# A change to a kernel

A Trainium2 kernel in raw Bass. Each change is traced through the code before it is run; then its result is given, and at the end why.

## The inputs

From the reference program:

~~~python
kernel_name = 'mk_prb_d1_jaxref_r4_92fa31'
~~~

The reference program's inputs, by name, type and shape:

~~~text
L0_attn_x: float32 [2, 1024, 512]
L0_attn_Wq: float32 [512, 512]
L0_attn_Wk: float32 [512, 512]
L0_attn_Wv: float32 [512, 512]
L0_attn_Wo: float32 [512, 512]
L0_ffn_router_weight: float32 [8, 512]
L0_ffn_e_score_correction_bias: float32 [8]
L0_ffn_gate_w: float32 [8, 352, 512]
L0_ffn_up_w: float32 [8, 352, 512]
L0_ffn_down_w: float32 [8, 512, 352]
L0_ffn_shared_gate_w: float32 [704, 512]
L0_ffn_shared_up_w: float32 [704, 512]
L0_ffn_shared_down_w: float32 [512, 704]
~~~

## The kernel

This version passes the check below. Parts that the changes do not touch are left out, as marked.

~~~python
# ... lines 1 to 5 stand in the diff
BF16 = mybir.dt.bfloat16
I32 = mybir.dt.int32
ALU = mybir.AluOpType
ACT = mybir.ActivationFunctionType
AX = mybir.AxisListType
B, S, D = 2, 1024, 512
T = B * S
H, DK = 16, 32
P = 128
NT = T // P
KC = D // P
TBW = 512
NTB = T // TBW
E, F = 8, 352
NSH = 2
NST = (2 * T + E * (P - 1)) // P
NSLOT = NST * P
FCH = [(0, 128), (128, 128), (256, 96)]
NORM_SLOTS, YS = 4, 4
FIRST_AT = [1, 8]
ROW_SLOTS, GS = 8, 4
EPS = 1e-5
ORDER = [half * (D // P) + n for n in range(D // P) for half in range(2)]
# ... lines 29 to 34 stand in the diff
MASKED = -1e30
def wait(eng, sem, value):
    if not (isinstance(value, int) and value <= 0):
        eng.wait_ge(sem, value)
def pipeline(eng, count, unroll, stages, back=0):
    deepest = max(lag for lag, _ in stages)
    first = max(1, -(-(deepest + back) // unroll))
    last = count // unroll
    def step(i, c):
        for lag, stage in stages:
            turn, at = divmod(c - lag, unroll)
            if isinstance(i, int):
                if 0 <= unroll * (i + turn) + at < count:
                    stage(i + turn, at)
            else:
                stage(i + turn, at)
    for i in range(min(first, last)):
        for c in range(unroll):
            step(i, c)
    if last > first:
        with eng.Fori(first, last) as i:
            for c in range(unroll):
                step(i, c)
    for c in range(count - unroll * last + deepest):
        step(last + c // unroll, c % unroll)
def moe_attention_kernel(nc, x, wqk, wv, wo, router, bias, gate, up, down, sgate, sup, sdown, out):
    qk_hi = nc.dram_tensor("qk_hi", [2 * D, T], F32, kind="Internal").ap()
    qk_lo = nc.dram_tensor("qk_lo", [2 * D, T], F32, kind="Internal").ap()
    v_dram = nc.dram_tensor("v_rows", [P, NT, H, 2 * DK], F32, kind="Internal").ap()
# ... lines 64 to 70 stand in the diff
        slot_of = ctx.enter_context(nc.sbuf_tensor("slot_of", [P, NT, 2], I32))
        entry = ctx.enter_context(nc.sbuf_tensor("entry", [P, NT, 2, 2], F32))
        slot_table = ctx.enter_context(nc.sbuf_tensor("slot_table", [P, NST, 2], F32))
        expert_of = ctx.enter_context(nc.sbuf_tensor("expert_of", [P, NST], I32))
        work = ctx.enter_context(nc.sbuf_tensor("work", [P, NT, D], F32))
        r_hi = ctx.enter_context(nc.sbuf_tensor("r_hi", [P, KC, E], F32R))
        r_lo = ctx.enter_context(nc.sbuf_tensor("r_lo", [P, KC, E], F32R))
        def counters(name, n):
            return [ctx.enter_context(nc.semaphore(f"{name}{k}")) for k in range(n)]
        w_loaded = counters("w_loaded", W_SLOTS)
        head_loaded = counters("head_loaded", HEAD_SLOTS)
# ... lines 82 to 84 left out
        qk_stored = counters("qk_stored", 2)
        (xt_stored,) = counters("xt_stored", 1)
        y_stored = counters("y_stored", YS)
        (experts_ready,) = counters("experts_ready", 1)
# ... lines 89 to 103 stand in the diff
                    blocks_ctx.enter_context(nc.sbuf_tensor(f"xt{n}", [P, 2, KC, TBW], F32R))
# ... lines 105 to 110 stand in the diff
                project_phase(nc, wqk, r_hi, r_lo, bias, xt, w_raw, w_loaded, ident, chosen, weight,
# ... lines 112 to 127 stand in the diff
    def sbuf(name, shape, dt=F32):
        return ctx.enter_context(nc.sbuf_tensor(name, shape, dt))
    def psum(name, shape):
        return ctx.enter_context(nc.psum_tensor(name, shape, F32))
# ... lines 132 to 137 stand in the diff
    c, (h, b) = g % HEAD_SLOTS, head_of(g)
    cols = slice(b * S, (b + 1) * S)
    for n, (q_src, k_src) in enumerate(((qk_hi, qk_hi), (qk_hi, qk_lo), (qk_lo, qk_hi))):
        at = slice(n * DK, (n + 1) * DK)
        eng.dma_start(qs[at, c, :].bitcast(F32), q_src[h * DK:(h + 1) * DK, cols]
                      ).then_inc(head_loaded[c], 16)
        eng.dma_start(ks[at, c, :].bitcast(F32), k_src[D + h * DK:D + (h + 1) * DK, cols]
                      ).then_inc(head_loaded[c], 16)
def wait_head_stored(eng, g, qk_stored):
    h, n = head_of(g)[0], len(qk_stored)
    for chunk in (h * DK // P, (D + h * DK) // P):
        at = ORDER.index(chunk)
        eng.wait_ge(qk_stored[at % n], 32 * (at // n + 1))
def row_numbers(slot_table, j):
    return bass.IndirectOffsetOnAxis(slot_table[:, j, 0:1].bitcast(I32), 0)
def load_expert(eng, e, gate, up, down, gu_sb, d_sb, expert_loaded):
# ... lines 154 to 157 left out
    at = len(FCH) * e
    eng.dma_start(d_sb[:, at:at + 2, :], down[e, 0:2 * P, :].rearrange("(k p) d -> p k d", p=P)
                  ).then_inc(loaded, 16)
    eng.dma_start(d_sb[0:FCH[-1][1], at + 2, :], down[e, 2 * P:F, :]).then_inc(loaded, 16)
def norm_phase(nc, x, wv, wqk, xt, w_raw, w_loaded, ident, v_dram, xn_dram, out, work, v_stored,
               xn_stored, zeros_stored, router, r_hi, r_lo, passed):
    with ExitStack() as ctx:
        sbuf, psum, sem = allocator(nc, ctx)
        U = NORM_SLOTS
# ... lines 167 to 205 left out
        with nc.Block() as block:
            @block.sync
            def _(sp):
                def load(i, c):
# ... lines 210 to 245 left out
            def _(dve):
# ... lines 247 to 259 left out
                def invert(i, c):
                    t = U * i + c
                    wait(dve, std_ready, t + 1)
                    nc.vector.reciprocal(rstd[:, c:c + 1], std[:, c:c + 1]).then_inc(rstd_ready, 1)
# ... lines 264 to 271 left out
                def lo(i, c):
# ... lines 273 to 299 left out
            def _(act):
# ... lines 301 to 311 left out
                def hi(i, c):
# ... lines 313 to 351 left out
def project_phase(nc, wqk, r_hi, r_lo, bias, xt, w_raw, w_loaded, ident, chosen, weight, earlier_of,
                  count_of, shared_w, sgate, sup, sdown, qk_hi, qk_lo, qs, ks, head_loaded, work,
                  norm_stored, zeros_stored, qk_stored, xt_dram, xt_stored, slot_table, slots_dram):
    with ExitStack() as ctx:
        sbuf, psum, sem = allocator(nc, ctx)
        U = 2
        CH = 2 * D // P
        w_hi = sbuf("w_hi", [P, U, KC, P], F32R)
        w_lo = sbuf("w_lo", [P, U, KC, P], F32R)
# ... lines 361 to 406 left out
        with nc.Block() as block:
# ... lines 408 to 481 left out
            def _(pe):
# ... lines 483 to 497 left out
                def multiply(i, c):
# ... lines 499 to 532 left out
            def _(pool):
# ... lines 534 to 585 left out
                hi, lo = shared_w[2]
                for n, part in ((2, (slice(0, P), slice(0, 2))), (3, (slice(0, w), slice(2, 3)))):
                    at = (*part, slice(0, D))
# ... lines 589 to 593 left out
            def _(dve):
# ... lines 595 to 599 left out
                def evacuate(i, c):
# ... lines 601 to 603 left out
                    for n in range(NTB):
                        cols = slice(n * TBW, (n + 1) * TBW)
                        wait(dve, q_hi_ready, NTB * t + n + 1)
                        nc.vector.tensor_tensor(stage_lo[:, c, cols], ps_q[n][:, :],
                                                stage_hi[:, c, cols].bitcast(F32),
                                                ALU.subtract).then_inc(q_lo_ready, 1)
# ... lines 610 to 631 left out
                pipeline(dve, CH, U, [(0, split), (1, evacuate), (0, weigh), (0, take_ranks)],
                         back=CH)
def fill_counts(cost, total, first, last, each):
    low, high = 0.0, 10000.0
    for _ in range(60):
        mid = (low + high) / 2
        if sum(max(0.0, mid - cost[c]) / each for c in range(first, last)) < total:
            low = mid
# ... lines 640 to 642 left out
    for c in range(first, last):
        want += max(0.0, high - cost[c]) / each
        counts[c] = min(total, round(want)) - done
# ... lines 646 to 659 stand in the diff
              (1, 0), (1, 6), (1, 1), (1, 5), (1, 2), (1, 7), (1, 3), (1, 4)]
    PIECES = [(t, k0, min(TBW, P * (t + 1) - k0)) for t, k0 in (
        (6, 0), (5, 0), (6, TBW), (7, 0), (7, TBW), (2, 0), (4, 0), (3, 0), (1, 0), (0, 0),
        (4, TBW), (5, TBW))]
    AHEAD = 2 * NB
# ... lines 665 to 674 stand in the diff
    DIAGONAL = [n for n, (qb, kt) in enumerate(BLOCKS) if kt >= 4 * qb]
    def span(n):
        qb, kt = BLOCKS[n]
# ... lines 678 to 681 left out
    NF = len(FCH)
    UNITS = NSH * NTB
    GROUP = 3 * KC
    UP_END = [2 * GROUP * (k + 1) for k in range(NF)]
# ... lines 686 to 700 left out
    def step_of(unit, m):
        return next(s for s in range(ALL) if FILLED[s + 1] > PER_UNIT * unit + m)
# ... lines 703 to 708 left out
    HIDDEN_AT, HIDDEN_HI_AT, HIDDEN_LO_AT = [chunks_at(2 * GROUP, lag) for lag in (1, 2, 3)]
    ADD_AT = {}
    for n in range(4 * UNITS):
# ... lines 712 to 717 stand in the diff
    BASE_AT = {0: 0, **{s + 4: unit + 1 for s, unit in STORE_AT.items() if unit + 1 < UNITS}}
    RAW_AT = {NB: 0, **{s + 2: ks[0] + 1 for s, ks in SPLIT_AT.items() if ks[0] + 1 < NF}}
    DOWN_RAW_AT = {2 * NB + 4 * k: k for k in range(NF)}
    TABLE_AT = STEPS // 2
    with ExitStack() as ctx:
        sbuf, psum, sem = allocator(nc, ctx)
# ... lines 724 to 728 left out
        row_stage = sbuf("row_stage", [QT, HS, P], F32R)
        NP, NPH, NPL = 4, 6, 5
        NM = 2
        prob = sbuf("prob", [P, NP, TBW])
# ... lines 733 to 740 stand in the diff
        d_raw = sbuf("d_raw", [P, NF, D])
        tanh = sbuf("tanh", [P, TBW])
        gated = sbuf("gated", [P, TBW])
        hid = sbuf("hid", [P, TBW])
# ... lines 745 to 755 left out
        before = sbuf("before", [P, NT, E])
# ... lines 757 to 776 left out
        lo_dve = sem("lo_dve")
# ... lines 778 to 788 stand in the diff
        gated_ready = sem("gated_ready")
# ... lines 790 to 801 left out
        d_lo_ready = sem("d_lo_ready")
# ... lines 803 to 808 stand in the diff
                    if 0 <= s - lag < STEPS:
                        stage(s - lag)
        with nc.Block() as block:
            @block.sync
            def _(sp):
# ... lines 814 to 818 left out
                def load_values(g):
                    c, (h, b) = g % V_SLOTS, head_of(g)
                    wait(sp, pv_done, NB * (g - V_SLOTS + 1))
                    sp.dma_start(vs[:, c, :, 0:2 * DK].bitcast(F32),
                                 v_dram[:, b * QT:(b + 1) * QT, h, :]).then_inc(values_loaded[c], 16)
                def place_output(s):
                    if s % NB not in ENDS:
                        return
                    g, half = s // NB, BLOCKS[s % NB][0]
                    (h, b), n = head_of(g), g % QUAD
                    at = slice(n * DK, (n + 1) * DK)
                    if g == 0 and half == 0:
                        for stored in qk_stored:
# ... lines 832 to 855 stand in the diff
                                 ).then_inc(xt_loaded, 16)
# ... lines 857 to 870 left out
                def load_gate_up(k):
                    f0, w = FCH[k]
                    wait(sp, gu_lo_ready, 2 * k)
                    for n, src in enumerate((sgate, sup)):
                        sp.dma_start(gu_raw[:, n, :, 0:w], src[1, :, :, f0:f0 + w]
                                     ).then_inc(gu_raw_loaded, 16)
# ... lines 877 to 882 stand in the diff
                    if s < V_SLOTS:
                        load_values(s)
                    if s % NB == NB // 2 and V_SLOTS <= s // NB - 1 < HEADS:
# ... lines 886 to 893 stand in the diff
                        store_acc(STORE_AT[s])
# ... lines 895 to 905 left out
                sp.wait_ge(acc_stored, 64 * UNITS)
                sp.wait_ge(table_loaded, 16)
            @block.gpsimd
            def _(pool):
# ... lines 910 to 1034 left out
                def lo(s):
# ... lines 1036 to 1050 left out
            def _(act):
# ... lines 1052 to 1076 left out
                def hi(s):
# ... lines 1078 to 1080 left out
                    nc.scalar.activation(prob_hi[:, s % NPH, 0:w], prob[:, s % NP, 0:w],
                                         ACT.Copy).then_inc(hi_ready, 1)
                def copy_o(s):
                    if s % NB not in ENDS:
# ... lines 1085 to 1091 stand in the diff
                    for n in TANH_AT.get(s, ()):
                        w = FCH[n % NF][1]
# ... lines 1094 to 1097 left out
                def hidden_hi(s):
                    for n in HIDDEN_HI_AT.get(s, ()):
                        w = FCH[n % NF][1]
                        act.wait_ge(hid_ready, n + 1)
# ... lines 1102 to 1107 stand in the diff
                        act.wait_ge(up_done, NF * LAST + k + 1)
                        act.wait_ge(gu_raw_loaded, 32 * (k + 1))
                        for n, w_hi in enumerate((sg_hi, su_hi)):
                            nc.scalar.activation(w_hi[:, :, f0:f0 + w], gu_raw[:, n, :, 0:w],
                                                 ACT.Copy).then_inc(gu_hi_ready, 1)
                    for k in DOWN_SPLIT_AT.get(s, ()):
                        f0, w = FCH[k]
                        act.wait_ge(y_done, 4 * (LAST + 1))
                        act.wait_ge(d_raw_loaded, 16 * (k + 1))
                        nc.scalar.activation(sd_hi[0:w, k, :], d_raw[0:w, k, :],
                                             ACT.Copy).then_inc(d_hi_ready, 1)
                for s in range(ALL):
                    for lag, stage in ((COPY, copy_o), (EXP, exp), (ROW + 1, row), (HI, hi),
                                       (ROW + 6, load_row)):
                        if 0 <= s - lag < STEPS:
                            stage(s - lag)
# ... lines 1124 to 1129 stand in the diff
                    g, c = s // NB, s // NB % HS
                    t, k0, w = PIECES[s % NB]
# ... lines 1132 to 1136 left out
                    if k0 + w == P * (t + 1):
                        nc.vector.tensor_tensor_reduce(
                            ps_m[s % NM][:, 0:w], ps_m[s % NM][:, 0:w], causal[:, TBW - w:], 1.0, MASKED,
                            ALU.add, ALU.max, maxima[:, c, t:t + 1]).then_inc(m_read, 1)
# ... lines 1141 to 1148 left out
                def lo(s):
# ... lines 1150 to 1153 left out
                    dve.wait_ge(hi_ready, s + 1)
                    wait(dve, pv_done, s - NPL + 1)
# ... lines 1156 to 1180 stand in the diff
                        dve.wait_ge(tanh_ready, n + 1)
                        wait(dve, hid_ready, n)
                        nc.vector.scalar_tensor_tensor(gated[0:w, :], tanh[0:w, :], 1.0,
                                                       ps_f[0][0:w, :], ALU.add,
                                                       ALU.mult).then_inc(gated_ready, 1)
                def hidden(s):
                    for n in HIDDEN_AT.get(s, ()):
                        w = FCH[n % NF][1]
                        dve.wait_ge(up_done, n + 1)
                        dve.wait_ge(gated_ready, n + 1)
                        wait(dve, hid_lo_ready, n)
                        nc.vector.scalar_tensor_tensor(hid[0:w, :], gated[0:w, :], 0.5,
                                                       ps_f[1][0:w, :], ALU.mult,
                                                       ALU.mult).then_inc(hid_ready, 1)
                def hidden_lo(s):
                    for n in HIDDEN_LO_AT.get(s, ()):
                        w = FCH[n % NF][1]
                        dve.wait_ge(hid_hi_ready, n + 1)
                        nc.vector.tensor_tensor(hid_lo[0:w, n % NF, :], hid[0:w, :],
                                                hid_hi[0:w, n % NF, :].bitcast(F32),
                                                ALU.subtract).then_inc(hid_lo_ready, 1)
                def add(s):
                    for n in ADD_AT.get(s, ()):
                        unit, q = divmod(n, 4)
                        dve.wait_ge(y_done, n + 1)
# ... lines 1206 to 1211 stand in the diff
                        for n, (w_hi, w_lo) in enumerate(((sg_hi, sg_lo), (su_hi, su_lo))):
                            dve.wait_ge(gu_hi_ready, 2 * k + n + 1)
                            nc.vector.tensor_tensor(w_lo[:, :, f0:f0 + w], gu_raw[:, n, :, 0:w],
                                                    w_hi[:, :, f0:f0 + w].bitcast(F32),
                                                    ALU.subtract).then_inc(gu_lo_ready, 1)
                    for k in DOWN_SPLIT_AT.get(s - 1, ()):
                        f0, w = FCH[k]
                        dve.wait_ge(d_hi_ready, k + 1)
                        nc.vector.tensor_tensor(sd_lo[0:w, k, :], d_raw[0:w, k, :],
                                                sd_hi[0:w, k, :].bitcast(F32),
                                                ALU.subtract).then_inc(d_lo_ready, 1)
                for s in range(ALL):
                    gate(s)
# ... lines 1225 to 1235 stand in the diff
                    g, c = s // NB, s // NB % HS
                    t, k0, w = PIECES[s % NB]
                    if s % NB == 0:
                        pe.wait_ge(head_loaded[c], 96 * (g // HS + 1))
# ... lines 1240 to 1243 left out
                def turn_row(s):
# ... lines 1245 to 1249 left out
                    nc.tensor.transpose(ps_row[0:QT, :], maxima[:, c, 0:QT],
                                        ident[:, :]).then_inc(row_turned, 1)
# ... lines 1252 to 1288 left out
                def gate_or_up(unit, m):
                    k, r = divmod(m, 2 * GROUP)
                    part, j = divmod(r, GROUP)
# ... lines 1292 to 1302 left out
                    w_hi, w_lo = ((sg_hi, sg_lo), (su_hi, su_lo))[part]
# ... lines 1304 to 1309 left out
                def down(unit, m):
# ... lines 1311 to 1318 left out
                    if term == 0 and k == 0:
                        if unit == LAST + 1 and q == 0:
                            pe.wait_ge(d_lo_ready, NF)
                        if q < 2:
                            pe.wait_ge((gated_ready, hid_ready)[q], NF * (unit + 1))
                        else:
                            pe.wait_ge(y_added, 4 * unit + q - 1)
                    if term == 0 and q == 0:
                        pe.wait_ge(hid_lo_ready, NF * unit + k + 1)
# ... lines 1328 to 1341 left out
                for s in range(ALL):
# ... lines 1343 to 1347 left out
                    if 0 <= s - VALUE < STEPS:
                        value(s - VALUE)
                    if not starts:
                        shared(s)
# ... lines 1352 to 1388 stand in the diff
                    sp.dma_start(out[bass.ds(t * P, P), :], y_tile[:, c, :]).then_inc(y_stored[c], 16)
                def first_experts(i, c):
                    t = U * i + c
# ... lines 1392 to 1398 stand in the diff
                    pool.wait_ge(lo_ready, j + 1)
                    pool.sem_inc(passed, 1)
                    nc.gpsimd.indirect_dma_start(
                        attended[:, j, :], None, xn_dram,
                        row_numbers(slot_table, j)).then_inc(gathered[j], 16)
            @block.scalar
            def _(act):
# ... lines 1406 to 1419 stand in the diff
                    t = U * i + c
                    wait(dve, hi_ready, t + 1)
# ... lines 1422 to 1441 stand in the diff
                    t = U * i + c
                    wait(pe, lo_ready, t + 1)
# ... lines 1444 to 1458 stand in the diff
        U = ROW_SLOTS
        R = GS
        NF = len(FCH)
# ... lines 1462 to 1467 left out
        units = work[:, 3 * R:4 * R, :].rearrange("p a d -> p (a d)")
# ... lines 1469 to 1476 stand in the diff
        ps_h = psum("ps_ht", [P, NF, P])
        ps_y = [psum(f"ps_ry{n}", [P, D]) for n in range(2)]
# ... lines 1479 to 1495 left out
        with nc.Block() as block:
# ... lines 1497 to 1505 left out
            def _(pool):
                def gather(j):
                    pool.wait_ge(x_turned, j - R + 1)
                    pool.sem_inc(passed, 1)
                    nc.gpsimd.indirect_dma_start(
                        xg[:, j % R, :], None, xn_dram,
                        row_numbers(slot_table, j)).then_inc(gathered[j % R], 16)
# ... lines 1513 to 1529 left out
            def _(act):
# ... lines 1531 to 1554 left out
                pipeline(act, NST, U, [(0, turn_x), (0, first_chunks), (1, gate_unit), (0, last_chunk)],
                         back=R)
# ... lines 1557 to 1598 left out
            def _(pe):
# ... lines 1600 to 1627 left out
                def down(i, c):
# ... lines 1629 to 1640 left out
def kernel(L0_attn_x, L0_attn_Wq, L0_attn_Wk, L0_attn_Wv, L0_attn_Wo, L0_ffn_router_weight,
# ... lines 1642 to 1654 left out
    a = {k: np.asarray(v) for k, v in dict(
# ... lines 1656 to 1658 left out
        sd=L0_ffn_shared_down_w).items()}
# ... lines 1660 to 1681 left out
~~~

## The check

Each version is built for the chip and then run in the instruction-level simulator with its race detector on. The run must end, and the outputs must be finite and agree with the reference within bounds. A version can fail by a data race, a semaphore race, a deadlock, NaN or inf, wrong values, a read of memory that it has not written, or a refusal by the build. The simulator fills memory that was never written with NaN and refuses most reads of bytes that still belong to an earlier tile.

## Change 1, to the kernel above

~~~diff
--- before.py
+++ after.py
@@ -1,5 +1,6 @@
 import concourse.bass as bass
 from concourse import mybir
+from collections import namedtuple
 from contextlib import ExitStack
 F32 = mybir.dt.float32
 F32R = mybir.dt.float32r
@@ -29,6 +30,7 @@
 HEAD_SLOTS = 4
 V_SLOTS = 2
 QUAD = P // DK
+QT = S // P
 W_SLOTS = 4
 ROUTE_SCALE = 2.5
 SCALE = DK ** -0.5
@@ -64,7 +66,8 @@
     row_dram = nc.dram_tensor("max_rows", [2 * H, S], F32, kind="Internal").ap()
     xn_dram = nc.dram_tensor("xn_rows", [T + P, D], F32, kind="Internal").ap()
     slots_dram = nc.dram_tensor("slots", [NSLOT, 2], F32, kind="Internal").ap()
-    den_dram = nc.dram_tensor("sums", [2 * B * H, TBW], F32, kind="Internal").ap()
+    sums_dram, inv_dram = [nc.dram_tensor(name, [2 * B * H // QUAD, QUAD * TBW], F32, kind="Internal").ap()
+                           for name in ("sums", "inverses")]
     xt_dram = nc.dram_tensor("xt_blocks", [NTB, P, 2, KC, TBW], F32, kind="Internal").ap()
     with ExitStack() as ctx:
         ident = ctx.enter_context(nc.sbuf_tensor("ident", [P, P], F32))
@@ -89,15 +92,32 @@
         gathered = counters("gathered", GS)
         expert_loaded = counters("expert_loaded", len(FIRST_AT))
         (passed,) = counters("passed", 1)
+        o_placed = counters("o_placed", 2)
+        sums_saved, sums_loaded, inverted, inv_saved, inv_spread, o_summed, o_ready = [
+            counters(name, 1)[0] for name in (
+                "sums_saved", "sums_loaded", "inverted", "inv_saved", "inv_spread", "o_summed", "o_ready")]
+        finish_ctx = ctx.enter_context(ExitStack())
+        split_at = nc.sbuf_base
+        shared_w = [tuple(ctx.enter_context(nc.sbuf_tensor(name + part, [P, KC, F], F32R))
+                          for part in ("_hi", "_lo")) for name in ("sg", "su")]
+        split_end = nc.sbuf_base
+        wo_hi, wo_lo = [nc.alloc_sbuf_tensor_at(f"wo{part}", [P, KC, D], F32R,
+                                                offset=split_at + n * KC * D * 4)
+                        for n, part in enumerate(("_hi", "_lo"))]
+        out_hi = nc.alloc_sbuf_tensor_at("a_hi", [P, 2, KC, P], F32R, offset=split_at + 2 * KC * D * 4)
+        rw_hi, rw_lo = [nc.alloc_sbuf_tensor_at(f"rw{part}", [P, KC, 2 * F], F32R,
+                                                offset=split_at + n * 2 * KC * F * 4)
+                        for n, part in enumerate(("_hi", "_lo"))]
+        assert 2 * KC * D * 4 + 2 * KC * P * 4 <= split_end - split_at == 4 * KC * F * 4
         with ExitStack() as shared_ctx:
-            shared_w = [tuple(shared_ctx.enter_context(nc.sbuf_tensor(name + part, shape, F32R))
-                              for part in ("_hi", "_lo"))
-                        for name, shape in (("sg", [P, KC, F]), ("su", [P, KC, F]),
-                                            ("sd", [P, len(FCH), D]))]
+            shared_w.append(tuple(
+                shared_ctx.enter_context(nc.sbuf_tensor("sd" + part, [P, len(FCH), D], F32R))
+                for part in ("_hi", "_lo")))
             chosen, weight, earlier_of = [
                 shared_ctx.enter_context(nc.sbuf_tensor(name, [P, NT, E], F32))
                 for name in ("chosen", "weight", "earlier_of")]
             count_of = shared_ctx.enter_context(nc.sbuf_tensor("count_of", [P, 1, E], F32))
+            wo_raw = nc.alloc_sbuf_tensor_at("wo_raw", [P, KC, D], F32, offset=nc.sbuf_base)
             first_block = shared_ctx.enter_context(nc.sbuf_tensor("xt0", [P, 2, KC, TBW], F32R))
             with nc.sbuf_tensor("w_raw", [P, W_SLOTS, KC, P], F32) as w_raw, ExitStack() as blocks_ctx:
                 xt = [first_block] + [
@@ -105,6 +125,10 @@
                     for n in range(1, NTB)]
                 norm_phase(nc, x, wv, wqk, xt, w_raw, w_loaded, ident, v_dram, xn_dram, out, work,
                            v_stored, xn_stored, zeros_stored, router, r_hi, r_lo, passed)
+                second_half = Half(*[finish_ctx.enter_context(
+                    nc.sbuf_tensor(name, shape, F32, side="right"))
+                    for name, shape in (("o_low1", [P, 4, P]), ("o_inv1", [P, 4, P]),
+                                        ("sums1", [P, QUAD * TBW // P]))])
                 qs, ks = [shared_ctx.enter_context(
                     nc.sbuf_tensor(name, [P, HEAD_SLOTS, S], F32R, side="right"))
                     for name in ("qs", "ks")]
@@ -112,16 +136,22 @@
                               earlier_of, count_of, shared_w, sgate, sup, sdown, qk_hi, qk_lo, qs,
                               ks, head_loaded, work, v_stored + xn_stored, zeros_stored, qk_stored,
                               xt_dram, xt_stored, slot_table, slots_dram)
-            attend_phase(nc, x, ident, qk_hi, qk_lo, qs, ks, head_loaded, v_dram, row_dram, den_dram, xt_dram,
-                         first_block, shared_w, sgate, sup, sdown, chosen, weight, earlier_of,
+            halves = [Half(*[shared_ctx.enter_context(nc.sbuf_tensor(name, shape, F32))
+                             for name, shape in (("o_low0", [P, 4, P]), ("o_inv0", [P, 4, P]),
+                                                 ("sums0", [P, QUAD * TBW // P]))]), second_half]
+            finish = Finish(nc, work, halves, sums_dram, inv_dram, o_placed, sums_saved, sums_loaded,
+                            inverted, inv_saved, inv_spread, o_summed, o_ready)
+            attend_phase(nc, x, ident, qk_hi, qk_lo, qs, ks, head_loaded, v_dram, row_dram, sums_dram, halves, finish, xt_dram,
+                         first_block, wo, wo_raw, wo_hi, wo_lo, shared_w, sgate, sup, sdown, chosen, weight, earlier_of,
                          count_of, slot_of, entry, slot_table, expert_of, slots_dram, out, work,
                          qk_stored, xt_stored)
         with nc.sbuf_tensor("gu_sb", [P, E * KC, 2 * F], F32) as gu_sb, \
                 nc.sbuf_tensor("d_sb", [P, E * len(FCH), D], F32) as d_sb, \
                 nc.sbuf_tensor("y_tile", [P, YS, D], F32) as y_tile:
-            out_phase(nc, wo, gate, up, down, ident, work, gu_sb, d_sb, out, y_tile, y_stored,
+            out_phase(nc, finish, wo_hi, wo_lo, out_hi, gate, up, down, ident, work, gu_sb, d_sb, out, y_tile, y_stored,
                       slot_table, xn_dram, gathered, passed, expert_loaded)
-            routed_phase(nc, gate, up, down, ident, gu_sb, d_sb, slot_table, expert_of, xn_dram,
+            finish_ctx.close()
+            routed_phase(nc, gate, up, down, ident, rw_hi, rw_lo, gu_sb, d_sb, slot_table, expert_of, xn_dram,
                          work, out, y_stored, gathered, passed, expert_loaded,
                          experts_ready)
 def allocator(nc, ctx):
@@ -132,6 +162,48 @@
     def sem(name):
         return ctx.enter_context(nc.semaphore(name))
     return sbuf, psum, sem
+Half = namedtuple("Half", "low inverse sums")
+class Finish:
+    def __init__(self, nc, attended, halves, sums_dram, inv_dram, o_placed, sums_saved, sums_loaded,
+                 inverted, inv_saved, inv_spread, o_summed, o_ready):
+        self.nc, self.halves, self.sums_dram, self.inv_dram = nc, halves, sums_dram, inv_dram
+        self.attended = attended.rearrange("p t (k q) -> p t k q", k=KC)
+        self.o_placed, self.sums_saved, self.sums_loaded = o_placed, sums_saved, sums_loaded
+        self.inverted, self.inv_saved, self.inv_spread = inverted, inv_saved, inv_spread
+        self.o_summed, self.o_ready = o_summed, o_ready
+    def place_of(self, k):
+        (h, b), half = head_of(k // 2 * QUAD), k % 2
+        return self.attended[:, b * QT + 4 * half:b * QT + 4 * half + 4, h // QUAD, :]
+    def load_sums(self, sp, k):
+        sp.wait_ge(self.sums_saved, 16 * (2 * QUAD * (k // 2 + 1) - 1 + k % 2))
+        sp.dma_start(self.halves[k % 2].sums[:, :],
+                     self.sums_dram[k:k + 1, :].rearrange("a (p n) -> (a p) n", p=P)
+                     ).then_inc(self.sums_loaded, 16)
+    def invert(self, dve, k):
+        dve.wait_ge(self.sums_loaded, 16 * (k + 1))
+        sums = self.halves[k % 2].sums
+        self.nc.vector.reciprocal(sums[:, :], sums[:, :]).then_inc(self.inverted, 1)
+    def save_inverses(self, sp, k):
+        sp.wait_ge(self.inverted, k + 1)
+        sp.dma_start(self.inv_dram[k:k + 1, :].rearrange("a (p n) -> (a p) n", p=P),
+                     self.halves[k % 2].sums[:, :]).then_inc(self.inv_saved, 16)
+    def spread_inverses(self, sp, k):
+        sp.wait_ge(self.inv_saved, 16 * (k + 1))
+        for n in range(QUAD):
+            sp.dma_start(self.halves[k % 2].inverse[n * DK:(n + 1) * DK].rearrange("p a q -> p (a q)"),
+                         self.inv_dram[k:k + 1, n * TBW:(n + 1) * TBW].broadcast_to([DK, TBW])
+                         ).then_inc(self.inv_spread, 16)
+    def sum_outputs(self, dve, k):
+        dve.wait_ge(self.o_placed[k % 2], 32 * QUAD * (k // 2 + 1))
+        of = self.place_of(k)
+        self.nc.vector.tensor_tensor(of, of, self.halves[k % 2].low[:, :, :], ALU.add
+                                     ).then_inc(self.o_summed, 1)
+    def normalize(self, dve, k):
+        dve.wait_ge(self.o_summed, k + 1)
+        dve.wait_ge(self.inv_spread, 16 * QUAD * (k + 1))
+        of = self.place_of(k)
+        self.nc.vector.tensor_tensor(of, of, self.halves[k % 2].inverse[:, :, :], ALU.mult
+                                     ).then_inc(self.o_ready, 1)
 def head_of(g):
     return QUAD * (g // (QUAD * B)) + g % QUAD, g // QUAD % B
 def load_head(eng, g, qk_hi, qk_lo, qs, ks, head_loaded):
@@ -646,14 +718,14 @@
         done += counts[c]
     counts[last - 1] += total - done
     return counts
-def attend_phase(nc, x, ident, qk_hi, qk_lo, qs, ks, head_loaded, v_dram, row_dram, den_dram, xt_dram, xt,
+def attend_phase(nc, x, ident, qk_hi, qk_lo, qs, ks, head_loaded, v_dram, row_dram, sums_dram, halves, finish, xt_dram, xt,
+                 wo, wo_raw, wo_hi, wo_lo,
                  shared_w, sgate, sup, sdown, chosen, weight, earlier_of, count_of, slot_of, entry,
                  slot_table, expert_of, slots_dram, out, attended, qk_stored, xt_stored):
     HS = HEAD_SLOTS
     NB = 12
     HEADS = B * H
     STEPS = HEADS * NB
-    QT = S // P
     ROWS = 3 * DK
     VW = 2 * DK + 2
     BLOCKS = [(0, 0), (0, 2), (0, 1), (0, 3),
@@ -665,10 +737,10 @@
     LO_DVE = [4, 8]
     LO_POOL = [n for n in range(NB) if n not in LO_DVE]
     EXP, HI, LO, VALUE = AHEAD, AHEAD + 1, AHEAD + 2, AHEAD + 6
-    COPY, PLACE, SPREAD, NORM = VALUE + 1, VALUE + 2, VALUE + 4, VALUE + 6
+    COPY, PLACE = VALUE + 1, VALUE + 2
+    SUMS, INVERT, SAVE, SPREAD, SUM, NORM = [VALUE + n for n in (4, 6, 7, 9, 10, 11)]
     ROW = NB + 2
-    DEEPEST = NORM + 1
-    ALL = STEPS + DEEPEST + 8
+    ALL = STEPS + VALUE + 4
     STARTS = [min(n for n in range(NB) if BLOCKS[n][0] == half) for half in range(2)]
     ENDS = [max(n for n in range(NB) if BLOCKS[n][0] == half) for half in range(2)]
     assert all(BLOCKS[n][1] == 0 for n in STARTS) and ENDS == [3, NB - 1]
@@ -712,6 +784,8 @@
         ADD_AT.setdefault(step_of(n // 4, Y_END[n % 4] - 1) + 1, []).append(n)
     LAST = NTB - 1
     SPLIT_AT = {step_of(LAST, UP_END[k] - 1) + 2: [k] for k in range(NF)}
+    WO_AT = step_of(UNITS - 1, UP_END[-1] - 1) + 2
+    WO_SPLIT_AT = {WO_AT + 8 + 2 * k: k for k in range(KC)}
     DOWN_SPLIT_AT = {step_of(LAST, PER_UNIT - 1) + 2 + 4 * k: [k] for k in range(NF)}
     XT_AT = {step_of(unit - 1, UP_END[-1] - 1) + 1: unit for unit in range(1, UNITS)}
     STORE_AT = {step_of(unit, PER_UNIT - 1) + 2: unit for unit in range(UNITS)}
@@ -733,8 +807,6 @@
         prob_hi = sbuf("prob_hi", [P, NPH, TBW], F32R)
         prob_lo = sbuf("prob_lo", [P, NPL, TBW], F32R)
         o_copy = sbuf("o_copy", [VW, 2, TBW])
-        o_low = sbuf("o_low", [P, 2, 4, P])
-        o_den = sbuf("o_den", [P, 2, 4, P])
         attended = attended.rearrange("p t (k q) -> p t k q", k=KC)
         (sg_hi, sg_lo), (su_hi, su_lo), (sd_hi, sd_lo) = shared_w
         gu_raw = sbuf("gu_raw", [P, 2, KC, P])
@@ -778,11 +850,10 @@
         lo_pool = sem("lo_pool")
         pv_done = sem("pv_done")
         o_copied = sem("o_copied")
-        o_placed = [sem(f"o_placed{n}") for n in range(2)]
-        den_saved = sem("den_saved")
-        normalizing = sem("normalizing")
-        o_ready = sem("o_ready")
         xt_loaded = sem("xt_loaded")
+        wo_loaded = sem("wo_loaded")
+        wo_hi_ready = sem("wo_hi_ready")
+        wo_lo_ready = sem("wo_lo_ready")
         gate_done = sem("gate_done")
         up_done = sem("up_done")
         tanh_ready = sem("tanh_ready")
@@ -803,6 +874,10 @@
         placing = sem("placing")
         entries_stored = sem("entries_stored")
         table_loaded = sem("table_loaded")
+        def finished(s):
+            return (0 <= s < STEPS - 1 and s % NB in ENDS and s // NB % QUAD == QUAD - 1)
+        def quad_half(s):
+            return 2 * (s // NB // QUAD) + BLOCKS[s % NB][0]
         def steps(stages):
             for s in range(ALL):
                 for lag, stage in stages:
@@ -832,24 +907,15 @@
                             sp.wait_ge(stored, 32 * (2 * D // P // len(qk_stored)))
                     sp.wait_ge(o_copied, 2 * g + half + 1)
                     if n == 0:
-                        wait(sp, o_ready, 2 * (g // QUAD - 1) + half + 1)
+                        wait(sp, finish.o_ready, 2 * (g // QUAD - 1) + half + 1)
                     tiles = slice(b * QT + 4 * half, b * QT + 4 * half + 4)
                     for into, rows in ((attended[at, tiles, h // QUAD, :], slice(0, DK)),
-                                       (o_low[at, half], slice(DK, 2 * DK))):
+                                       (halves[half].low[at], slice(DK, 2 * DK))):
                         sp.dma_start(into, o_copy[rows, half, :].rearrange("p (a q) -> p a q", a=4)
-                                     ).then_inc(o_placed[half], 16)
-                    o = 2 * g + half
-                    sp.dma_start(den_dram[o:o + 1, :], o_copy[2 * DK:2 * DK + 1, half, :]
-                                 ).then_inc(den_saved, 16)
-                def spread_sums(s):
-                    if s % NB not in ENDS:
-                        return
-                    g, half = s // NB, BLOCKS[s % NB][0]
-                    n, o = g % QUAD, 2 * g + half
-                    sp.wait_ge(den_saved, 16 * (o + 1))
-                    sp.dma_start(o_den[n * DK:(n + 1) * DK, half].rearrange("p a q -> p (a q)"),
-                                 den_dram[o:o + 1, :].broadcast_to([DK, TBW])
-                                 ).then_inc(o_placed[half], 16)
+                                     ).then_inc(finish.o_placed[half], 16)
+                    k = 2 * (g // QUAD) + half
+                    sp.dma_start(sums_dram[k:k + 1, n * TBW:(n + 1) * TBW],
+                                 o_copy[2 * DK:2 * DK + 1, half, :]).then_inc(finish.sums_saved, 16)
                 def load_xt(unit):
                     wait(sp, up_done, NF * unit)
                     sp.dma_start(xt[:, :, :, :].bitcast(F32), xt_dram[unit % NTB]
@@ -877,6 +943,9 @@
                 def load_shared_down(k):
                     f0, w = FCH[k]
                     sp.dma_start(d_raw[0:w, k, :], sdown[1, f0:f0 + w, :]).then_inc(d_raw_loaded, 16)
+                def load_wo():
+                    sp.wait_ge(up_done, NF * UNITS)
+                    sp.dma_start(wo_raw[:, :, :], wo).then_inc(wo_loaded, 16)
                 for s in range(ALL):
                     if s % NB == 0 and HS <= s // NB + 1 < HEADS:
                         next_head(s // NB + 1)
@@ -886,8 +955,12 @@
                         load_values(s // NB - 1)
                     if 0 <= s - PLACE < STEPS:
                         place_output(s - PLACE)
-                    if 0 <= s - SPREAD < STEPS:
-                        spread_sums(s - SPREAD)
+                    for lag, stage in ((SUMS, finish.load_sums), (SAVE, finish.save_inverses),
+                                       (SPREAD, finish.spread_inverses)):
+                        if finished(s - lag):
+                            stage(sp, quad_half(s - lag))
+                    if s == WO_AT:
+                        load_wo()
                     if s in XT_AT:
                         load_xt(XT_AT[s])
                     if s in STORE_AT:
@@ -1085,7 +1158,8 @@
                         return
                     g, half = s // NB, BLOCKS[s % NB][0]
                     act.wait_ge(pv_done, s + 1)
-                    wait(act, o_placed[half], 48 * g)
+                    wait(act, finish.o_placed[half], 32 * g)
+                    wait(act, finish.sums_saved, 16 * (2 * g + half - 1))
                     nc.scalar.activation(o_copy[:, half, :], ps_o[0:VW, :],
                                          ACT.Copy).then_inc(o_copied, 1)
                 def gate_tanh(s):
@@ -1102,6 +1176,13 @@
                         wait(act, y_done, 4 * (n // NF))
                         nc.scalar.activation(hid_hi[0:w, n % NF, :], hid[0:w, :],
                                              ACT.Copy).then_inc(hid_hi_ready, 1)
+                def split_wo(s):
+                    if s in WO_SPLIT_AT:
+                        k = WO_SPLIT_AT[s]
+                        act.wait_ge(up_done, NF * UNITS)
+                        act.wait_ge(wo_loaded, 16)
+                        nc.scalar.activation(wo_hi[:, k, :], wo_raw[:, k, :],
+                                             ACT.Copy).then_inc(wo_hi_ready, 1)
                 def split_shared(s):
                     for k in SPLIT_AT.get(s, ()):
                         f0, w = FCH[k]
@@ -1124,6 +1205,7 @@
                     gate_tanh(s)
                     hidden_hi(s)
                     split_shared(s)
+                    split_wo(s)
             @block.vector
             def _(dve):
                 def maximum(s):
@@ -1156,25 +1238,6 @@
                     nc.vector.tensor_tensor(prob_lo[:, s % NPL, 0:w], prob[:, s % NP, 0:w],
                                             prob_hi[:, s % NPH, 0:w].bitcast(F32),
                                             ALU.subtract).then_inc(lo_dve, 1)
-                def finished(s):
-                    return s % NB in ENDS and s // NB % QUAD == QUAD - 1
-                def sum_outputs(s):
-                    if not finished(s):
-                        return
-                    g, half = s // NB, BLOCKS[s % NB][0]
-                    h, b = head_of(g)
-                    of = attended[:, b * QT + 4 * half:b * QT + 4 * half + 4, h // QUAD, :]
-                    dve.wait_ge(o_placed[half], 48 * (g + 1))
-                    nc.vector.tensor_tensor(of, of, o_low[:, half], ALU.add).then_inc(normalizing, 1)
-                    nc.vector.reciprocal(o_den[:, half], o_den[:, half]).then_inc(normalizing, 1)
-                def normalize(s):
-                    if not finished(s):
-                        return
-                    g, half = s // NB, BLOCKS[s % NB][0]
-                    h, b = head_of(g)
-                    of = attended[:, b * QT + 4 * half:b * QT + 4 * half + 4, h // QUAD, :]
-                    dve.wait_ge(normalizing, 2 * (2 * (g // QUAD) + half + 1))
-                    nc.vector.tensor_tensor(of, of, o_den[:, half], ALU.mult).then_inc(o_ready, 1)
                 def gate(s):
                     for n in GATE_AT.get(s, ()):
                         w = FCH[n % NF][1]
@@ -1206,6 +1269,13 @@
                         dve.wait_ge(base_loaded, 64 * (unit + 1))
                         nc.vector.tensor_tensor(y_acc[:, q, :], ps_f[q % 2][:, :], y_acc[:, q, :],
                                                 ALU.add).then_inc(y_added, 1)
+                def split_wo(s):
+                    if s - 1 in WO_SPLIT_AT:
+                        k = WO_SPLIT_AT[s - 1]
+                        dve.wait_ge(wo_hi_ready, k + 1)
+                        nc.vector.tensor_tensor(wo_lo[:, k, :], wo_raw[:, k, :],
+                                                wo_hi[:, k, :].bitcast(F32),
+                                                ALU.subtract).then_inc(wo_lo_ready, 1)
                 def split_shared(s):
                     for k in SPLIT_AT.get(s - 1, ()):
                         f0, w = FCH[k]
@@ -1225,11 +1295,15 @@
                     hidden(s)
                     hidden_lo(s)
                     add(s)
-                    for lag, stage in ((0, maximum), (LO, lo), (NORM, sum_outputs),
-                                       (NORM + 1, normalize)):
+                    for lag, stage in ((0, maximum), (LO, lo)):
                         if 0 <= s - lag < STEPS:
                             stage(s - lag)
+                    for lag, stage in ((INVERT, finish.invert), (SUM, finish.sum_outputs),
+                                       (NORM, finish.normalize)):
+                        if finished(s - lag):
+                            stage(dve, quad_half(s - lag))
                     split_shared(s)
+                    split_wo(s)
             @block.tensor
             def _(pe):
                 def maximum(s):
@@ -1352,37 +1426,38 @@
                     for lag, stage in ((0, maximum), (ROW, turn_row)):
                         if 0 <= s - lag < STEPS:
                             stage(s - lag)
-def out_phase(nc, wo, gate, up, down, ident, attended, gu_sb, d_sb, out, y_tile, y_stored,
+def out_phase(nc, finish, wo_hi, wo_lo, out_hi, gate, up, down, ident, attended, gu_sb, d_sb, out, y_tile, y_stored,
               slot_table, xn_dram, gathered, passed, expert_loaded):
     with ExitStack() as ctx:
         sbuf, psum, sem = allocator(nc, ctx)
         U = YS
         R = 2
-        wo_raw = d_sb[:, E * len(FCH) - KC:, :]
-        wo_hi = sbuf("wo_hi", [P, KC, D], F32R)
-        wo_lo = sbuf("wo_lo", [P, KC, D], F32R)
-        a_hi = sbuf("a_hi", [P, R, KC, P], F32R)
+        a_hi = out_hi
         a_lo = sbuf("a_lo", [P, R, KC, P], F32R)
         ps_y = [psum(f"ps_ay{n}", [P, D]) for n in range(R)]
         x_loaded = [sem(f"xr_loaded{n}") for n in range(U)]
-        wo_loaded = [sem(f"wo_loaded{k}") for k in range(KC)]
-        wo_hi_ready = sem("wo_hi_ready")
-        wo_lo_ready = sem("wo_lo_ready")
         hi_ready = sem("a_hi_ready")
         lo_ready = sem("a_lo_ready")
         y_done = sem("a_y_done")
         added = sem("a_added")
+        LAST = 2 * B * H // QUAD - 1
         def tile_of(t):
             return attended[:, bass.ds(t, 1), :].rearrange("p a (k q) -> p (a k) q", k=KC)
         with nc.Block() as block:
             @block.sync
             def _(sp):
-                for k in range(KC):
-                    sp.dma_start(wo_raw[:, k, :], wo[:, k, :]).then_inc(wo_loaded[k], 16)
                 def load(i, c):
                     t = U * i + c
                     wait(sp, y_stored[c], 16 * i)
                     sp.dma_start(y_tile[:, c, :], out[bass.ds(t * P, P), :]).then_inc(x_loaded[c], 16)
+                def last_outputs(i, c):
+                    t = U * i + c
+                    if t == 0:
+                        finish.load_sums(sp, LAST)
+                    if t == 1:
+                        finish.save_inverses(sp, LAST)
+                    if t == 2:
+                        finish.spread_inverses(sp, LAST)
                 def store(i, c):
                     t = U * i + c
                     wait(sp, added, t + 1)
@@ -1392,7 +1467,7 @@
                     if isinstance(t, int) and t in FIRST_AT:
                         e = FIRST_AT.index(t)
                         load_expert(sp, e, gate, up, down, gu_sb, d_sb, expert_loaded)
-                pipeline(sp, NT, U, [(0, load), (0, first_experts), (2, store)], back=NT)
+                pipeline(sp, NT, U, [(0, load), (0, last_outputs), (0, first_experts), (2, store)], back=NT)
             @block.gpsimd
             def _(pool):
                 for j in range(GS):
@@ -1406,14 +1481,10 @@
                 def hi(i, c):
                     t = U * i + c
                     wait(act, y_done, t - R + 1)
+                    if t == NT - 4:
+                        act.wait_ge(finish.o_ready, LAST + 1)
                     nc.scalar.activation(a_hi[:, c % R], tile_of(t), ACT.Copy).then_inc(hi_ready, 1)
-                def split_wo(i, c):
-                    if isinstance(i, int) and i == 0 and c == 0:
-                        for k in range(KC):
-                            act.wait_ge(wo_loaded[k], 16)
-                            nc.scalar.activation(wo_hi[:, k, :], wo_raw[:, k, :],
-                                                 ACT.Copy).then_inc(wo_hi_ready, 1)
-                pipeline(act, NT, U, [(0, hi), (0, split_wo)])
+                pipeline(act, NT, U, [(0, hi)], back=NT)
             @block.vector
             def _(dve):
                 def lo(i, c):
@@ -1422,20 +1493,21 @@
                     nc.vector.tensor_tensor(a_lo[:, c % R], tile_of(t),
                                             a_hi[:, c % R].bitcast(F32),
                                             ALU.subtract).then_inc(lo_ready, 1)
+                def last_outputs(i, c):
+                    t = U * i + c
+                    if t == 1:
+                        finish.invert(dve, LAST)
+                    if t == 5:
+                        finish.sum_outputs(dve, LAST)
+                    if t == 6:
+                        finish.normalize(dve, LAST)
                 def add(i, c):
                     t = U * i + c
                     wait(dve, y_done, t + 1)
                     wait(dve, x_loaded[c], 16 * (i + 1))
                     nc.vector.tensor_tensor(y_tile[:, c, :], ps_y[c % R][:, :], y_tile[:, c, :],
                                             ALU.add).then_inc(added, 1)
-                def split_wo(i, c):
-                    if isinstance(i, int) and i == 0 and c == 0:
-                        for k in range(KC):
-                            dve.wait_ge(wo_hi_ready, k + 1)
-                            nc.vector.tensor_tensor(wo_lo[:, k, :], wo_raw[:, k, :],
-                                                    wo_hi[:, k, :].bitcast(F32),
-                                                    ALU.subtract).then_inc(wo_lo_ready, 1)
-                pipeline(dve, NT, U, [(0, lo), (0, split_wo), (1, add)])
+                pipeline(dve, NT, U, [(0, lo), (0, last_outputs), (1, add)], back=NT)
             @block.tensor
             def _(pe):
                 def multiply(i, c):
@@ -1444,15 +1516,13 @@
                     wait(pe, added, t - R + 1)
                     n = 0
                     for k in range(KC):
-                        if isinstance(i, int) and i == 0 and c == 0:
-                            pe.wait_ge(wo_lo_ready, k + 1)
                         for a, b in ((a_hi, wo_hi), (a_hi, wo_lo), (a_lo, wo_hi)):
                             last = nc.tensor.matmul(ps_y[c % R][:, :], a[:, c % R, k, :], b[:, k, :],
                                                     start=(n == 0), stop=(n == 3 * KC - 1))
                             n += 1
                     last.then_inc(y_done, 1)
-                pipeline(pe, NT, U, [(0, multiply)])
-def routed_phase(nc, gate, up, down, ident, gu_sb, d_sb, slot_table, expert_of, xn_dram, work, out,
+                pipeline(pe, NT, U, [(0, multiply)], back=NT)
+def routed_phase(nc, gate, up, down, ident, rw_hi, rw_lo, gu_sb, d_sb, slot_table, expert_of, xn_dram, work, out,
                  y_stored, gathered, passed, expert_loaded, experts_ready):
     with ExitStack() as ctx:
         sbuf, psum, sem = allocator(nc, ctx)
@@ -1469,8 +1539,7 @@
         silu, hid = [units[:, n * HR * F:(n + 1) * HR * F].rearrange("p (u f) -> p u f", u=HR)
                      for n in range(2)]
         hid_t = work[:, 2 * R:2 * R + HR, 0:NF * P].rearrange("p u (k t) -> p u k t", k=NF)
-        w_hi = sbuf("rw_hi", [P, KC, 2 * F], F32R)
-        w_lo = sbuf("rw_lo", [P, KC, 2 * F], F32R)
+        w_hi, w_lo = rw_hi, rw_lo
         ps_t = psum("ps_xt", [P, KC, P])
         ps_g = [psum(f"ps_rg{n}", [P, TBW]) for n in range(2)]
         ps_u = [psum(f"ps_ru{n}", [P, TBW]) for n in range(2)]
~~~

### Trace

1. Hunks in order.
   - Imports `namedtuple`; `QT` becomes global.
   - `den_dram` gives way to `sums_dram` and `inv_dram`, each [16, 2048].
   - New outer semaphores: `o_placed` x2, `sums_saved`, `sums_loaded`, `inverted`, `inv_saved`, `inv_spread`, `o_summed`, `o_ready`.
   - `sg`/`su` hi/lo move outward. `wo_hi`, `wo_lo`, `a_hi`, `rw_hi`, `rw_lo` alias them, and `wo_raw` aliases `xt0`.
   - `halves` (low, inverse, sums) and class `Finish` are added.
   - In attend, new lags and a shorter `ALL`; the sp, act and dve stages change, and a `wo` load and split are added.
   - In out_phase the last quad half is finished and the loops are unrolled. Routed_phase takes `rw_*` as arguments.

2. Alias sizes. Each of `sg_hi`, `sg_lo`, `su_hi`, `su_lo` is 4·352·4 = 5632 bytes, together 22528. `wo` hi/lo take 16384 and `a_hi` 4096, giving 20480. `rw` takes 2·11264 = 22528 exactly. The assert holds. `wo_raw` (8192) lies inside `xt0` (16384).

3. Space in out_phase, in bytes per partition. ident 512, slot_of 128, entry 256, slot_table 312, expert_of 156, work 32768 and r_hi/r_lo 256 make 34388. Adding 22528, gu_sb 90112, d_sb 49152 and y_tile 8192 gives 204372. `a_lo` adds 4096, and the right-hand half adds 2048+2048+64 = 4160. The total is 212628 against about 212,800, so about 200 bytes are left. Padding of two odd sizes costs about 12. It fits narrowly, if the limit is that figure. Attend changes by 4160+4160−8192 = +128. Project gains 4160; its other buffers are left out, so its total cannot be formed.

4. Can `wo_raw` overwrite live `xt`? `load_wo` has `sp.wait_ge(up_done, NF * UNITS)`, which follows the last up product, and TensorE completes matmuls in program order. `split_wo` on act waits on the same count and on `wo_loaded` 16 before it writes over `sg`/`su`. The dve split waits `wo_hi_ready` k+1. The down products read `sd`, which is not aliased. This is ordered.

5. Do all four splits run? AHEAD = 24, VALUE = 30, ALL = 384+34 = 418. The last dve split is at WO_AT+15, or 17 steps after the last up matmul, while 36 down matmuls remain. The fill counts sit in left-out lines, so whether that stays below 418 cannot be settled. If it does not, `wo_lo` keeps stale bytes. This remains a risk.

6. Lags. The last in-phase half is k=14, from s = 31·12+3 = 375. NORM is VALUE+11 = 41, giving step 416 < 418. The last placement, s=383, runs at 415. `finished` excludes s=383, which is k=15 = LAST. Every stage is covered.

7. First quad with V = VALUE. Half 0 ends at 39: load_sums 43+V, invert 45+V, save 46+V, spread 48+V, sum 49+V, normalize 50+V. Half 1 ends at 47: load_sums 51+V, invert 53+V. The next quad places at 53+V, waiting for `o_ready` 1, and at 61+V, waiting for 2. The producers come earlier in each queue, so there is no cycle. `load_sums` k=0 waits 16·7; index 7 is issued at 49+V, later on sp. For k=1 the wait is 16·8, and index 8 follows at 53+V. Both are full counts of what has been issued.

8. Buffer reuse. `sums` is reloaded for k+2 only after sp waited `inv_saved`. `inverse` is rewritten after `inverted` k+3, which dve issues after normalize(k), and sp had already waited for `o_ready` in place_output. `low` is rewritten after `o_ready`. `inv_spread` 64(k+1) cannot be met by spread(k+1), since invert(k+1) follows normalize(k)'s wait on dve. `o_placed[half]` at 128 cannot be met by the next quad, whose placement waits for `o_ready`.

9. Is the act wait on `sums_saved` sound? copy_o(g, half) waits 16·(2g+half−1), covering indices up to 2g+half−2. For g=1, half=0 that is 16, while index 1 from (0,1) may already be issued. Formerly `spread_sums` made sp wait on `den_saved` after each save, and that wait is gone within a quad. copy(0,1) waits for value 0, so indices 0 and 1 can be in flight together. The Trainium skill on DMA warns that two in-flight DMAs sharing a semaphore can fill each other's count. On hardware this is a real weakness.

10. Does the checker object to it? The unchanged code has a comparable pattern. `load_shared_down(k)` issues three loads at steps 24, 28, 32 on one `d_raw_loaded`, with no wait printed inside it, and act waits 16·(k+1) for each. That version passes, which suggests that ascending counts of transfers issued by sp are accepted. The older separate `wo_loaded[k]` counters point the other way. The question stays partly open.

11. Phase boundary. `place_output(383)` may still be reading `o_copy` when attend ends, since the old dve wait on 48·(g+1) is gone. In out_phase sp waits `sums_saved` 16·64 at t=0, before load_expert at t=1. dve waits `o_placed[1]` 32·4·8 = 1024 at t=5. The early expert writes cover gu_sb 0..22528 and low d_sb slots. `o_copy` sits past sd, xt0, halves and 30720 bytes of prob buffers, so well above 22528, probably still within gu_sb. The bytes of `low1` and `sums1` outlive the phase through `finish_ctx`; half 0 has been consumed by normalize(14).

12. out_phase by hand. `back=NT` gives first ≥ 4 and last = 4, so no dynamic loop runs and `t == ...` compares integers.
   - t=0: sp load_sums.
   - t=1: dve lo(1), invert. act hi(1) needs no y_done, so sp's save_inverses proceeds.
   - t=2: spread, then store(0), whose add(0) dve issues at c=1.
   - t=5 and 6: sum and normalize.
   - k=15 is h group 3, b=1, tiles 12..15. act waits `o_ready` 16 at t=12, and dve reached 15 in attend plus 1 here.
   - Gathers write tiles 0..3 only. No cycle appears.

13. PE's removed `wo_lo_ready` wait relies on the phase boundary, since the splits are now an earlier block's work. `a_hi` reuse still waits for `y_done`. In routed_phase `rw_*` overwrites `wo`/`a_hi` only after out_phase's block. New vector operands are SBUF F32 or F32R starting at partition 0, which is legal. Half 1's loads write `sums1` before its reciprocal reads it.

14. Weighing. No certain fault is found. The riskiest new access is act's reuse of `o_copy` behind the shared `sums_saved`, closed by `wait(act, finish.sums_saved, 16 * (2 * g + half - 1))` only if the checker takes one queue's counts in order. A semaphore race ranks first among failures, then space, then the `wo` split steps. The forecast is a pass with moderate confidence.

Verdict before the run: it passes the check (chance of passing: 60 in 100).

### Result

The version failed with a semaphore race.

~~~text
SemaphoreRace: Activation (I-4036) waits for semaphore $134 sums_saved0 >= 16, which can be met by SP (I-1904) (incremented it to 16) and also by SP (I-1917) (incremented it to 32): on hardware the wait may pass after either.
~~~

## Trying a fix

Step 9 found this: SP I-1904 and I-1917 are saves 0 and 1 on `sums_saved0`, and Activation I-4036 is `copy_o(1, 0)` waiting for 16, meant for save 0. A counter per half supplies the missing order; `load_sums` and `place_output` must use the same counter.

~~~diff
--- before.py
+++ after.py
@@ -94,7 +94,8 @@
         (passed,) = counters("passed", 1)
         o_placed = counters("o_placed", 2)
-        sums_saved, sums_loaded, inverted, inv_saved, inv_spread, o_summed, o_ready = [
+        sums_saved = counters("sums_saved", 2)
+        sums_loaded, inverted, inv_saved, inv_spread, o_summed, o_ready = [
             counters(name, 1)[0] for name in (
-                "sums_saved", "sums_loaded", "inverted", "inv_saved", "inv_spread", "o_summed", "o_ready")]
+                "sums_loaded", "inverted", "inv_saved", "inv_spread", "o_summed", "o_ready")]
         finish_ctx = ctx.enter_context(ExitStack())
         split_at = nc.sbuf_base
@@ -176,5 +177,5 @@
         return self.attended[:, b * QT + 4 * half:b * QT + 4 * half + 4, h // QUAD, :]
     def load_sums(self, sp, k):
-        sp.wait_ge(self.sums_saved, 16 * (2 * QUAD * (k // 2 + 1) - 1 + k % 2))
+        sp.wait_ge(self.sums_saved[k % 2], 16 * QUAD * (k // 2 + 1))
         sp.dma_start(self.halves[k % 2].sums[:, :],
                      self.sums_dram[k:k + 1, :].rearrange("a (p n) -> (a p) n", p=P)
@@ -916,5 +917,5 @@
                     k = 2 * (g // QUAD) + half
                     sp.dma_start(sums_dram[k:k + 1, n * TBW:(n + 1) * TBW],
-                                 o_copy[2 * DK:2 * DK + 1, half, :]).then_inc(finish.sums_saved, 16)
+                                 o_copy[2 * DK:2 * DK + 1, half, :]).then_inc(finish.sums_saved[half], 16)
                 def load_xt(unit):
                     wait(sp, up_done, NF * unit)
@@ -1160,5 +1161,5 @@
                     act.wait_ge(pv_done, s + 1)
                     wait(act, finish.o_placed[half], 32 * g)
-                    wait(act, finish.sums_saved, 16 * (2 * g + half - 1))
+                    wait(act, finish.sums_saved[half], 16 * g)
                     nc.scalar.activation(o_copy[:, half, :], ps_o[0:VW, :],
                                          ACT.Copy).then_inc(o_copied, 1)
~~~

Save g of a half follows `o_copied` of `copy_o(g, half)`, hence its wait for 16·g, so no later save can fill the count. `load_sums` waits for 64 per quad, up to 512, and SP issues the next quad's save of that half afterwards. One more semaphore is used. Faults that the first race may have hidden are the `wo` split steps and the aliases; they keep the chance moderate. Chance of passing: 77 in 100.

The patched version passed the check.

The run confirms that the race on `sums_saved` is gone and that none of the feared faults shows in the check; the patched version was not run on a chip. The patch cures the fault. It puts no order between saves 0 and 1, as "supplies the missing order" might suggest: it takes save 1 off the counter on which `copy_o(1, 0)` waits, and orders each later save on a counter after the wait before it. It costs one more semaphore and gives up no overlap: each changed wait covers only saves of its own half. An SP wait on `sums_saved` after each save would also close it, with more order than needed.

## Why change 1 failed

The rule is that, for two DMAs in flight on one semaphore, an increment which a wait did not count is safe only when it is ordered after the wait, or after the increments that the wait counted. Here SP's order of issue gives neither.

Before the change, `spread_sums` made SP wait for `den_saved` at `16 * (o + 1)` at step 7+VALUE, ahead of the next save at 13+VALUE.

A chip can be harmed. The Trainium skill's DMA page says that DMAs in flight on one semaphore can fill each other's counts, and that HWDGE completion is not FIFO per issuing engine. Activation could then overwrite the sum row of `o_copy` before the first save has read it.

The trace in hindsight. Step 9 found the exact pair and the removed wait, and called it a real weakness. Step 10 then weakened it because `load_shared_down` "suggests that ascending counts of transfers issued by sp are accepted", and step 14 made the pass depend on that. One similar-looking passing pattern stood in for the rule, against the DMA page that step 9 had cited. The printed lines do not show why `d_raw_loaded` is not reported, so it proved nothing either way.

The printed code was enough: no SP wait on `sums_saved` comes before `load_sums` at 43+VALUE, long after both saves.

Step 7's counts in `load_sums` and step 8's argument for `inv_spread` hold on recount. The worries of steps 3, 5 and 11 (space, late `wo` splits, `o_copy` at the phase boundary) concern lines that the patched version keeps. It passed the check with them: the build accepted the space, and neither of the other two showed a fault there; the chip was not tried.

To carry over. When a change removes a wait that the issuing queue made between two DMAs counting on one semaphore, check for every partial count that the next DMA's increment is ordered after the wait, or after the increments that the wait counts. The order of issue on one queue does not close that.
